# Start-up of the table lookup: split load of the first table, finer id and low-part hand-offs, tensor engine warm-up, rebalanced clears

A Trainium2 kernel in raw Bass, reviewed for correctness before it was run.

## The reference

~~~python
import numpy as np
import jax
import jax.numpy as jnp
def _softmax(x, axis=-1):
    return jax.nn.softmax(x, axis=axis)
def _gelu(x):
    return jax.nn.gelu(x, approximate=True)
def _silu(x):
    return jax.nn.silu(x)
def _sigmoid(x):
    return jax.nn.sigmoid(x)
def _layernorm(x, axis=-1, eps=1e-05):
    m = jnp.mean(x, axis=axis, keepdims=True)
    v = jnp.var(x, axis=axis, keepdims=True)
    return (x - m) / jnp.sqrt(v + eps)
def _scatter_add(tgt, idx, src, axis=0):
    return tgt.at[idx].add(src)
def _segment_sum(src, seg, n):
    return jax.ops.segment_sum(src, seg, n)
kernel_name = 'mk_dlrm_tower_d1_rec_r8_a22263'
def setup_inputs(seed: int=0):
    np.random.seed(seed)
    _w = jnp.asarray
    def _rec_inputs():
        import jax
        import jax.numpy as jnp
        _tk = jax.random.key(seed)
        ids = jnp.stack([jax.random.randint(jax.random.fold_in(_tk, 200 + f), (512,), 0, v, jnp.int32) for f, v in enumerate([1250, 1000, 1250, 125000, 12500, 1000, 12500, 12500, 1250, 1250, 1250, 1000, 12500, 1250, 12500, 1250, 1000, 1000, 1250, 12500, 12500, 12500, 1000, 1250, 1000, 1000])], axis=1)
        tbl_0 = 0.05 * jax.random.normal(jax.random.fold_in(_tk, 500 + 0), (1250, 128), jnp.float32)
        tbl_1 = 0.05 * jax.random.normal(jax.random.fold_in(_tk, 500 + 1), (1000, 128), jnp.float32)
        tbl_2 = 0.05 * jax.random.normal(jax.random.fold_in(_tk, 500 + 2), (1250, 128), jnp.float32)
        tbl_3 = 0.05 * jax.random.normal(jax.random.fold_in(_tk, 500 + 3), (125000, 128), jnp.float32)
        tbl_4 = 0.05 * jax.random.normal(jax.random.fold_in(_tk, 500 + 4), (12500, 128), jnp.float32)
        tbl_5 = 0.05 * jax.random.normal(jax.random.fold_in(_tk, 500 + 5), (1000, 128), jnp.float32)
        tbl_6 = 0.05 * jax.random.normal(jax.random.fold_in(_tk, 500 + 6), (12500, 128), jnp.float32)
        tbl_7 = 0.05 * jax.random.normal(jax.random.fold_in(_tk, 500 + 7), (12500, 128), jnp.float32)
        tbl_8 = 0.05 * jax.random.normal(jax.random.fold_in(_tk, 500 + 8), (1250, 128), jnp.float32)
        tbl_9 = 0.05 * jax.random.normal(jax.random.fold_in(_tk, 500 + 9), (1250, 128), jnp.float32)
        tbl_10 = 0.05 * jax.random.normal(jax.random.fold_in(_tk, 500 + 10), (1250, 128), jnp.float32)
        tbl_11 = 0.05 * jax.random.normal(jax.random.fold_in(_tk, 500 + 11), (1000, 128), jnp.float32)
        tbl_12 = 0.05 * jax.random.normal(jax.random.fold_in(_tk, 500 + 12), (12500, 128), jnp.float32)
        tbl_13 = 0.05 * jax.random.normal(jax.random.fold_in(_tk, 500 + 13), (1250, 128), jnp.float32)
        tbl_14 = 0.05 * jax.random.normal(jax.random.fold_in(_tk, 500 + 14), (12500, 128), jnp.float32)
        tbl_15 = 0.05 * jax.random.normal(jax.random.fold_in(_tk, 500 + 15), (1250, 128), jnp.float32)
        tbl_16 = 0.05 * jax.random.normal(jax.random.fold_in(_tk, 500 + 16), (1000, 128), jnp.float32)
        tbl_17 = 0.05 * jax.random.normal(jax.random.fold_in(_tk, 500 + 17), (1000, 128), jnp.float32)
        tbl_18 = 0.05 * jax.random.normal(jax.random.fold_in(_tk, 500 + 18), (1250, 128), jnp.float32)
        tbl_19 = 0.05 * jax.random.normal(jax.random.fold_in(_tk, 500 + 19), (12500, 128), jnp.float32)
        tbl_20 = 0.05 * jax.random.normal(jax.random.fold_in(_tk, 500 + 20), (12500, 128), jnp.float32)
        tbl_21 = 0.05 * jax.random.normal(jax.random.fold_in(_tk, 500 + 21), (12500, 128), jnp.float32)
        tbl_22 = 0.05 * jax.random.normal(jax.random.fold_in(_tk, 500 + 22), (1000, 128), jnp.float32)
        tbl_23 = 0.05 * jax.random.normal(jax.random.fold_in(_tk, 500 + 23), (1250, 128), jnp.float32)
        tbl_24 = 0.05 * jax.random.normal(jax.random.fold_in(_tk, 500 + 24), (1000, 128), jnp.float32)
        tbl_25 = 0.05 * jax.random.normal(jax.random.fold_in(_tk, 500 + 25), (1000, 128), jnp.float32)
        _rk = jax.random.fold_in(_tk, 7)
        r_dense_features = -0.000520686 + 1.00062 * jax.random.normal(jax.random.fold_in(_rk, 101), (512, 128), jnp.float32)
        W_top1 = 0.0405887 * jax.random.normal(jax.random.fold_in(_tk, 801), (607, 512), jnp.float32)
        W_top2 = 0.0441942 * jax.random.normal(jax.random.fold_in(_tk, 802), (512, 256), jnp.float32)
        W_top3 = 0.0625 * jax.random.normal(jax.random.fold_in(_tk, 803), (256, 1), jnp.float32)
        b_top1 = jnp.zeros((512,), jnp.float32)
        b_top2 = jnp.zeros((256,), jnp.float32)
        return (r_dense_features, ids, tbl_0, tbl_1, tbl_2, tbl_3, tbl_4, tbl_5, tbl_6, tbl_7, tbl_8, tbl_9, tbl_10, tbl_11, tbl_12, tbl_13, tbl_14, tbl_15, tbl_16, tbl_17, tbl_18, tbl_19, tbl_20, tbl_21, tbl_22, tbl_23, tbl_24, tbl_25, W_top1, b_top1, W_top2, b_top2, W_top3)
    r_dense_features, ids, tbl_0, tbl_1, tbl_2, tbl_3, tbl_4, tbl_5, tbl_6, tbl_7, tbl_8, tbl_9, tbl_10, tbl_11, tbl_12, tbl_13, tbl_14, tbl_15, tbl_16, tbl_17, tbl_18, tbl_19, tbl_20, tbl_21, tbl_22, tbl_23, tbl_24, tbl_25, W_top1, b_top1, W_top2, b_top2, W_top3 = _rec_inputs()
    def _L0_rec_setup():
        import jax, jax.numpy as jnp
        import numpy as np
        F = 26
        N = F + 1
        _TRIU_I, _TRIU_J = np.triu_indices(N, k=1)
        key = jax.random.key(seed)
        k1, k2 = jax.random.split(key)
        B, D = (2048, 128)
        dense_features = jax.random.normal(k1, (B, D), dtype=jnp.float32)
        sparse_features = jax.random.normal(k2, (B, F, D), dtype=jnp.float32)
        return {'dense_features': dense_features, 'sparse_features': sparse_features}
    _L0_rec_all = _L0_rec_setup()
    _L0_rec_in = {k: v for k, v in _L0_rec_all.items() if k in ()}
    del _L0_rec_all
    return {'r_dense_features': r_dense_features, 'ids': ids, 'tbl_0': tbl_0, 'tbl_1': tbl_1, 'tbl_2': tbl_2, 'tbl_3': tbl_3, 'tbl_4': tbl_4, 'tbl_5': tbl_5, 'tbl_6': tbl_6, 'tbl_7': tbl_7, 'tbl_8': tbl_8, 'tbl_9': tbl_9, 'tbl_10': tbl_10, 'tbl_11': tbl_11, 'tbl_12': tbl_12, 'tbl_13': tbl_13, 'tbl_14': tbl_14, 'tbl_15': tbl_15, 'tbl_16': tbl_16, 'tbl_17': tbl_17, 'tbl_18': tbl_18, 'tbl_19': tbl_19, 'tbl_20': tbl_20, 'tbl_21': tbl_21, 'tbl_22': tbl_22, 'tbl_23': tbl_23, 'tbl_24': tbl_24, 'tbl_25': tbl_25, 'W_top1': W_top1, 'b_top1': b_top1, 'W_top2': W_top2, 'b_top2': b_top2, 'W_top3': W_top3}
def reference(r_dense_features, ids, tbl_0, tbl_1, tbl_2, tbl_3, tbl_4, tbl_5, tbl_6, tbl_7, tbl_8, tbl_9, tbl_10, tbl_11, tbl_12, tbl_13, tbl_14, tbl_15, tbl_16, tbl_17, tbl_18, tbl_19, tbl_20, tbl_21, tbl_22, tbl_23, tbl_24, tbl_25, W_top1, b_top1, W_top2, b_top2, W_top3):
    import jax
    import jax.numpy as jnp
    def _L0_rec_ref(dense_features, sparse_features):
        import jax, jax.numpy as jnp
        import numpy as np
        F = 26
        N = F + 1
        _TRIU_I, _TRIU_J = np.triu_indices(N, k=1)
        combined = jnp.concatenate([dense_features[:, None, :], sparse_features], axis=1)
        interactions = jnp.einsum('bnd,bmd->bnm', combined, combined)
        interactions_flat = interactions[:, _TRIU_I, _TRIU_J]
        return jnp.concatenate([dense_features, interactions_flat], axis=1)
    e = jnp.stack([tbl_0[ids[:, 0]], tbl_1[ids[:, 1]], tbl_2[ids[:, 2]], tbl_3[ids[:, 3]], tbl_4[ids[:, 4]], tbl_5[ids[:, 5]], tbl_6[ids[:, 6]], tbl_7[ids[:, 7]], tbl_8[ids[:, 8]], tbl_9[ids[:, 9]], tbl_10[ids[:, 10]], tbl_11[ids[:, 11]], tbl_12[ids[:, 12]], tbl_13[ids[:, 13]], tbl_14[ids[:, 14]], tbl_15[ids[:, 15]], tbl_16[ids[:, 16]], tbl_17[ids[:, 17]], tbl_18[ids[:, 18]], tbl_19[ids[:, 19]], tbl_20[ids[:, 20]], tbl_21[ids[:, 21]], tbl_22[ids[:, 22]], tbl_23[ids[:, 23]], tbl_24[ids[:, 24]], tbl_25[ids[:, 25]]], axis=1)
    z = _L0_rec_ref(r_dense_features, e)
    z = z.reshape(z.shape[0], -1)
    h = jnp.concatenate([z, r_dense_features], axis=1)
    h = jnp.maximum(h @ W_top1 + b_top1, 0.0)
    h = jnp.maximum(h @ W_top2 + b_top2, 0.0)
    y = h @ W_top3
    return y
_drawn_inputs = setup_inputs
def setup_inputs(seed=0):
    import zlib
    import numpy as np
    out = dict(_drawn_inputs(seed))
    spreads = {'b_top1': (0.0, 0.1), 'b_top2': (0.0, 0.1)}
    factors = {}
    for name, (base, spread) in spreads.items():
        noise = np.random.default_rng([zlib.crc32(name.encode()), seed]).standard_normal(out[name].shape)
        drawn = base * np.exp(spread * noise) if base else spread * noise
        out[name] = jnp.asarray(drawn.astype(out[name].dtype))
    for name, factor in factors.items():
        out[name] = (out[name] * factor).astype(out[name].dtype)
    return out
~~~

## The kernel before

This version passed the check below.

~~~python
from contextlib import ExitStack
import concourse.bass as bass
from concourse import mybir
F32 = mybir.dt.float32
F32R = mybir.dt.float32r
F16 = mybir.dt.float16
I32 = mybir.dt.int32
ALU = mybir.AluOpType
ACT = mybir.ActivationFunctionType
P = 128
Q = 32
NQ = P // Q
HALF = Q // 2
FIELDS = 26
N = FIELDS + 1
COLS = N - 1
RUN = -(-COLS // NQ)
FOUND = [1, 5, 11, 16, 17, 22, 24, 25]
CHUNKS = 8
GROUPS = [(0, 2), (3, 3), (7, 4), (11, 1), (13, 4), (19, 2), (21, 2), (24, 1)]
NG = len(GROUPS)
GATHERED = [v - 1 for first, many in GROUPS for v in range(first, first + many) if v]
assert sorted(FOUND + GATHERED) == list(range(FIELDS))
AFTER_PICK = {3: [0, 1], 4: [2, 3], 5: [4, 5], 6: [6, 7], 7: []}
AFTER_PICKS = [0, 1, 2]
AFTER_GRAMS = [[3], [0, 1], [0, 1]]
AFTER_BLOCK = [[[4], [5], [6], []], [[2, 3], [4], [5], [6]], [[2], [3], [4], [5]]]
AFTER_LAYER2 = [[7], [7], [6]]
AFTER_LAYER3 = [[], [], [7]]
def quadrant_columns(g):
    return min(RUN, COLS - RUN * g)
def pair_row(c, k):
    return c * N - c * (c + 1) // 2 + k - c - 1
def dlrm(nc, dense, ids, tables, w1, b1, w2, b2, w3, out):
    batch = dense.shape[0]
    tiles = batch // P
    n1, n2 = w1.shape[1], w2.shape[1]
    u1, u2 = n1 // P, n2 // P
    half = u1 // 2
    npair = N * (N - 1) // 2
    height = tables[FOUND[0]].shape[0] // CHUNKS
    ctx = ExitStack()
    with ctx:
        def sb(name, shape, dt=F32):
            return ctx.enter_context(nc.sbuf_tensor(name, shape, dt))
        def bank(name):
            return ctx.enter_context(nc.psum_tensor(name, [P, 512], F32))
        def sem(name):
            return ctx.enter_context(nc.semaphore(name))
        ids_sb = sb("ids_sb", [P, tiles, FIELDS], I32)
        ids16 = sb("ids16", [P, tiles, len(FOUND)], F16)
        dense_sb = sb("dense_sb", [P, tiles, P])
        rows = sb("rows", [P, tiles, len(GATHERED), P])
        vecs = sb("vecs", [P, tiles, P, N])
        dense_t = sb("dense_t", [P, tiles, P])
        pair_dots = sb("pair_dots", [P, RUN, P])
        h1 = sb("h1", [P, u1, P])
        h2 = sb("h2", [P, u2, P])
        y_sb = sb("y_sb", [P, tiles])
        row_int = sb("row_int", [P, CHUNKS], I32)
        row = sb("row", [P, CHUNKS])
        table = sb("table", [height, 2, CHUNKS * P])
        high = sb("high", [height, 2, CHUNKS * P], F32R)
        low = sb("low", [height, 2, CHUNKS * P], F32R)
        wanted = sb("wanted", [P, 2, batch], F16)
        onehot = sb("onehot", [height, 2, CHUNKS, batch], F32R)
        minus_row = sb("minus_row", [P, CHUNKS])
        distance = sb("distance", [height, batch])
        one = sb("one", [P, 1])
        w_pair = sb("w_pair", [P, RUN, n1])
        w_dense = sb("w_dense", [P, n1])
        w_again = sb("w_again", [P, n1])
        w2_sb = sb("w2_sb", [P, u1, n2])
        w3_sb = sb("w3_sb", [P, u2])
        b1_sb = sb("b1_sb", [P, u1])
        b2_sb = sb("b2_sb", [P, u2])
        zero = sb("zero", [P, 1])
        ident = sb("ident", [P, P])
        ident16 = sb("ident16", [P, P], F16)
        turned = [bank(f"turned{i}") for i in range(2)]
        gram = [bank(f"gram{i}") for i in range(2)]
        acc = [bank(f"acc{i}") for i in range(2)]
        top = [bank(f"top{i}") for i in range(2)]
        sent_ids, picked = acc, top
        ids_loaded = sem("ids_loaded")
        dense_loaded = sem("dense_loaded")
        table_loaded = [sem(f"table_loaded{s}") for s in range(2)]
        w1_dense_loaded = sem("w1_dense_loaded")
        weights_loaded = sem("weights_loaded")
        gathered = {f: sem(f"gathered{f}") for f in GATHERED}
        zero_made = sem("zero_made")
        weights_cleared = sem("weights_cleared")
        weights_summed = sem("weights_summed")
        ident_cleared = sem("ident_cleared")
        ident_made = sem("ident_made")
        ident16_made = sem("ident16_made")
        row_int_made = sem("row_int_made")
        row_made = sem("row_made")
        ids16_made = sem("ids16_made")
        grams_cleared = sem("grams_cleared")
        ids_sent = sem("ids_sent")
        wanted_made = sem("wanted_made")
        high_made = sem("high_made")
        low_made = sem("low_made")
        onehot_made = sem("onehot_made")
        minus_row_made = sem("minus_row_made")
        distance_made = sem("distance_made")
        last_chunk_made = sem("last_chunk_made")
        rows_picked = sem("rows_picked")
        picked_placed = sem("picked_placed")
        transposed = sem("transposed")
        placed = [sem(f"placed_from_bank{b}") for b in range(2)]
        gram_done = sem("gram_done")
        spread = [sem("spread_by_vector"), sem("spread_by_scalar")]
        layer1_done = sem("layer1_done")
        relu1 = [sem("relu1_by_scalar"), sem("relu1_by_vector")]
        layer2_done = sem("layer2_done")
        relu2 = [sem("relu2_by_scalar"), sem("relu2_by_vector")]
        layer3_done = sem("layer3_done")
        y_kept = sem("y_kept")
        stored = sem("stored")
        MISC = 4
        block = ctx.enter_context(nc.Block())
        CLEARED = [(0, 2), (2, 4), (4, RUN)]
        def clear_weights(memset, e):
            lo, hi = CLEARED[e]
            memset(w_pair[:, lo:hi, :].rearrange("p j n -> p (j n)"), 0.0).then_inc(weights_cleared, 1)
        @block.sync
        def _(sp):
            def load_table(m):
                if m >= 2:
                    sp.wait_ge(low_made, m - 1)
                sp.dma_start(table[:, m % 2, :], tables[FOUND[m]].rearrange("(p c) d -> p (c d)", c=CHUNKS)
                             ).then_inc(table_loaded[m % 2], 16)
            def load_pairs(columns):
                for c in columns:
                    g, j = c // RUN, c % RUN
                    r = P + pair_row(c, c + 1)
                    sp.dma_start(w_pair[Q * g + c + 1:Q * g + N, j, :],
                                 w1[r:r + N - 1 - c, :]).then_inc(weights_loaded, 16)
            sp.dma_start(ids_sb[:, :, :], ids.rearrange("(p t) f -> p t f", t=tiles)).then_inc(ids_loaded, 16)
            load_table(0)
            load_table(1)
            sp.dma_start(dense_sb[:, :, :], dense.rearrange("(p t) d -> p t d", t=tiles)).then_inc(dense_loaded, 16)
            sp.wait_ge(weights_cleared, len(CLEARED))
            share = -(-COLS // (len(FOUND) - 2))
            for m in range(2, len(FOUND)):
                load_table(m)
                load_pairs(range(share * (m - 2), min(share * (m - 1), COLS)))
            sp.dma_start(w_dense[:, :], w1[0:P, :]).then_inc(w1_dense_loaded, 16)
            sp.dma_start(w_again[:, :], w1[P + npair:P + npair + P, :]).then_inc(w1_dense_loaded, 16)
            sp.dma_start(b1_sb[:, :], b1.rearrange("(u p) -> p u", p=P), allow_slow_non_contiguous=True
                         ).then_inc(weights_loaded, 16)
            sp.dma_start(b2_sb[:, :], b2.rearrange("(u p) -> p u", p=P), allow_slow_non_contiguous=True
                         ).then_inc(weights_loaded, 16)
            sp.dma_start(w3_sb[:, :], w3.rearrange("(u p) o -> p (u o)", p=P), allow_slow_non_contiguous=True
                         ).then_inc(weights_loaded, 16)
            sp.dma_start(w2_sb[:, :, :], w2.rearrange("(u p) n -> p u n", p=P)).then_inc(weights_loaded, 16)
            sp.wait_ge(y_kept, tiles)
            sp.dma_start(out.rearrange("(p t) o -> p (t o)", t=tiles), y_sb[:, :]).then_inc(stored, 16)
            sp.wait_ge(stored, 16)
        @block.gpsimd
        def _(pool):
            pool.memset(ident[:, :], 0.0).then_inc(ident_cleared, 1)
            pool.wait_ge(ident_cleared, 1)
            pool.affine_select(out=ident[:, :], in_=ident[:, :], compare_op=ALU.not_equal, fill=1.0, base=0,
                               pattern=[[-1, P]], channel_multiplier=1).then_inc(ident_made, 1)
            pool.iota(row_int[:, :], pattern=[[1, CHUNKS]], base=0,
                      channel_multiplier=CHUNKS).then_inc(row_int_made, 1)
            clear_weights(pool.memset, 0)
            pool.wait_ge(ids_loaded, 16)
            for t in range(tiles):
                for n, f in enumerate(GATHERED):
                    if t:
                        pool.wait_ge(gathered[f], 16 * t)
                    pool.indirect_dma_start(
                        out=rows[:, t, n, :], out_offset=None, in_=tables[f],
                        in_offset=bass.IndirectOffsetOnAxis(ap=ids_sb[:, t, f:f + 1], axis=0),
                    ).then_inc(gathered[f], 16)
        def place(eng, copy, t, n):
            first, many = GROUPS[n]
            eng.wait_ge(transposed, t * NG + n + 1)
            src = turned[n % 2][:, 0:many * P].rearrange("d (n p) -> d n p", n=many)
            if first == 0:
                copy(dense_t[:, t, :], src[:, 0, :])
            copy(vecs[:, t, :, first:first + many].rearrange("d p n -> d n p"), src).then_inc(placed[n % 2], 1)
        def spread_columns(eng, copy, e, t):
            for h in range(2):
                eng.wait_ge(gram_done, t * 2 + h + 1)
                for q in (2 * e, 2 * e + 1):
                    src = gram[h][Q * q:Q * q + Q, 0:HALF * COLS].rearrange("k (p c) -> k c p", c=COLS)
                    for g in range(NQ):
                        w = quadrant_columns(g)
                        last = copy(pair_dots[Q * g:Q * g + Q, 0:w, Q * q + HALF * h:Q * q + HALF * h + HALF],
                                    src[:, RUN * g:RUN * g + w, :])
                last.then_inc(spread[e], 1)
        @block.vector
        def _(dve):
            dve.memset(zero[:, :], 0.0).then_inc(zero_made, 1)
            dve.memset(one[:, :], 1.0).then_inc(minus_row_made, 1)
            for h in range(2):
                dve.memset(gram[h][:, :], 0.0).then_inc(grams_cleared, 1)
            dve.wait_ge(ident_made, 1)
            dve.tensor_copy(ident16[:, :], ident[:, :]).then_inc(ident16_made, 1)
            dve.wait_ge(row_int_made, 1)
            dve.tensor_copy(row[:, :], row_int[:, :]).then_inc(row_made, 1)
            dve.tensor_scalar(minus_row[:, :], row_int[:, :], -1.0, None, ALU.mult).then_inc(minus_row_made, 1)
            dve.wait_ge(ids_loaded, 16)
            for m, f in enumerate(FOUND):
                last = dve.tensor_copy(ids16[:, :, m], ids_sb[:, :, f])
            last.then_inc(ids16_made, 1)
            clear_weights(dve.memset, 2)
            dve.wait_ge(row_made, 1)
            for m in range(len(FOUND)):
                dve.wait_ge(high_made, m + 1)
                if m >= 2:
                    dve.wait_ge(rows_picked, m - 1)
                dve.tensor_tensor(low[:, m % 2, :], table[:, m % 2, :], high[:, m % 2, :],
                                  ALU.subtract).then_inc(low_made, 1)
                dve.wait_ge(wanted_made, m + 1)
                for c in range(CHUNKS - 1):
                    dve.tensor_scalar(onehot[:, m % 2, c, :], wanted[0:height, m % 2, :], row[0:height, c:c + 1],
                                      None, ALU.is_equal).then_inc(onehot_made, 1)
            dve.wait_ge(w1_dense_loaded, 32)
            dve.tensor_tensor(w_dense[:, :], w_dense[:, :], w_again[:, :], ALU.add).then_inc(weights_summed, 1)
            dve.wait_ge(weights_loaded, (MISC + COLS) * 16)
            def place_mine(t, groups):
                for n in groups:
                    if n % 2 == 0:
                        place(dve, dve.tensor_copy, t, n)
            place_mine(1, AFTER_PICKS)
            for t in range(tiles):
                spread_columns(dve, dve.tensor_copy, 0, t)
                if t + 1 < tiles:
                    place_mine(t + 1, AFTER_GRAMS[t] + sum(AFTER_BLOCK[t], []))
                dve.wait_ge(layer1_done, t * 2 + 2)
                for u in range(half, u1):
                    last = dve.tensor_scalar(h1[:, u, :], acc[1][:, (u - half) * P:(u - half + 1) * P],
                                             b1_sb[:, u:u + 1], 0.0, ALU.add, ALU.max)
                last.then_inc(relu1[1], 1)
                dve.wait_ge(layer2_done, t * 2 + 2)
                dve.tensor_scalar(h2[:, 1, :], top[1][:, 0:P], b2_sb[:, 1:2], 0.0, ALU.add,
                                  ALU.max).then_inc(relu2[1], 1)
                if t + 1 < tiles:
                    place_mine(t + 1, AFTER_LAYER2[t])
                dve.wait_ge(layer3_done, t + 1)
                dve.tensor_copy(y_sb[:, t:t + 1], top[0][:, P:P + 1]).then_inc(y_kept, 1)
                if t + 1 < tiles:
                    place_mine(t + 1, AFTER_LAYER3[t])
        @block.scalar
        def _(act):
            def copy(dst, src):
                return act.activation(dst, src, ACT.Copy)
            def place_picked(m):
                act.wait_ge(rows_picked, m + 1)
                v = FOUND[m] + 1
                copy(vecs[:, :, :, v].rearrange("d t p -> d (t p)"),
                     picked[m % 2][:, :]).then_inc(picked_placed, 1)
                for n in AFTER_PICK.get(m, []):
                    place(act, copy, 0, n)
            def split(m):
                act.wait_ge(table_loaded[m % 2], m // 2 * 16 + 16)
                if m >= 2:
                    act.wait_ge(rows_picked, m - 1)
                copy(high[:, m % 2, :], table[:, m % 2, :]).then_inc(high_made, 1)
            act.wait_ge(zero_made, 1)
            clear_weights(lambda cells, _: copy(cells, zero[:, 0:1].to_broadcast(list(cells.shape))), 1)
            split(0)
            for m in range(len(FOUND)):
                act.wait_ge(ids_sent, m + 1)
                if m >= 2:
                    act.wait_ge(onehot_made, (m - 1) * (CHUNKS - 1))
                copy(wanted[:, m % 2, :], sent_ids[m % 2][:, :]).then_inc(wanted_made, 1)
                if m:
                    split(m)
                act.wait_ge(minus_row_made, 2)
                act.wait_ge(wanted_made, m + 1)
                act.activation(distance[:, :], wanted[0:height, m % 2, :], ACT.Abs,
                               bias=minus_row[0:height, CHUNKS - 1:CHUNKS]).then_inc(distance_made, 1)
                act.wait_ge(distance_made, m + 1)
                act.activation(onehot[:, m % 2, CHUNKS - 1, :], distance[:, :], ACT.Relu, scale=-1.0,
                               bias=one[0:height, :]).then_inc(last_chunk_made, 1)
                if m >= 1:
                    place_picked(m - 1)
            place_picked(len(FOUND) - 1)
            act.wait_ge(weights_loaded, (MISC + COLS) * 16)
            def place_mine(t, groups):
                for n in groups:
                    if n % 2 == 1:
                        place(act, copy, t, n)
            place_mine(1, AFTER_PICKS)
            for t in range(tiles):
                spread_columns(act, copy, 1, t)
                if t + 1 < tiles:
                    place_mine(t + 1, AFTER_GRAMS[t] + sum(AFTER_BLOCK[t][:half], []))
                act.wait_ge(layer1_done, t * 2 + 1)
                for u in range(half):
                    last = act.activation(h1[:, u, :], acc[0][:, u * P:(u + 1) * P], ACT.Relu,
                                          bias=b1_sb[:, u:u + 1])
                last.then_inc(relu1[0], 1)
                if t + 1 < tiles:
                    place_mine(t + 1, sum(AFTER_BLOCK[t][half:], []))
                act.wait_ge(layer2_done, t * 2 + 1)
                act.activation(h2[:, 0, :], top[0][:, 0:P], ACT.Relu, bias=b2_sb[:, 0:1]).then_inc(relu2[0], 1)
                if t + 1 < tiles:
                    place_mine(t + 1, AFTER_LAYER2[t] + AFTER_LAYER3[t])
        @block.tensor
        def _(pe):
            def send_ids(m):
                if m >= 2:
                    pe.wait_ge(wanted_made, m - 1)
                for t in range(tiles):
                    last = pe.matmul(sent_ids[m % 2][:, t * P:(t + 1) * P],
                                     ids16[:, t, m:m + 1].to_broadcast([P, P]), ident16[:, :], start=True, stop=True)
                last.then_inc(ids_sent, 1)
            def pick(m):
                pe.wait_ge(low_made, m + 1)
                if m >= 2:
                    pe.wait_ge(picked_placed, m - 1)
                for c in range(CHUNKS):
                    if c < CHUNKS - 1:
                        pe.wait_ge(onehot_made, m * (CHUNKS - 1) + c + 1)
                    else:
                        pe.wait_ge(last_chunk_made, m + 1)
                    for part in (high, low):
                        last = pe.matmul(picked[m % 2][:, :], part[:, m % 2, c * P:(c + 1) * P],
                                         onehot[:, m % 2, c, :], start=(c == 0 and part is high),
                                         stop=(c == CHUNKS - 1 and part is low))
                last.then_inc(rows_picked, 1)
            def transposes(t, groups):
                for n in groups:
                    first, many = GROUPS[n]
                    if t or n >= 2:
                        pe.wait_ge(placed[n % 2], (t * NG + n) // 2)
                    for v in range(first, first + many):
                        if v == 0:
                            pe.wait_ge(dense_loaded, 16)
                            src = dense_sb[:, t, :]
                        else:
                            pe.wait_ge(gathered[v - 1], 16 * (t + 1))
                            src = rows[:, t, GATHERED.index(v - 1), :]
                        last = pe.transpose(turned[n % 2][:, (v - first) * P:(v - first + 1) * P], src, ident[:, :])
                    last.then_inc(transposed, 1)
            def grams(t):
                pe.wait_ge(picked_placed, len(FOUND))
                for b in range(2):
                    pe.wait_ge(placed[b], (t + 1) * NG // 2)
                if t:
                    for e in range(2):
                        pe.wait_ge(spread[e], t * 2)
                for h in range(2):
                    for m in range(HALF):
                        for q in range(NQ):
                            p = Q * q + HALF * h + m
                            last = pe.matmul(gram[h][Q * q:Q * q + N, m * COLS:(m + 1) * COLS],
                                             vecs[:, t, p, :], vecs[:, t, p, 0:COLS], start=True, stop=True)
                    last.then_inc(gram_done, 1)
            def layers(t):
                following = t + 1 < tiles
                if t:
                    pe.wait_ge(y_kept, t)
                for u in range(u1):
                    pe.matmul(acc[u // half][:, u % half * P:(u % half + 1) * P], w_dense[:, u * P:(u + 1) * P],
                              dense_t[:, t, :], start=(u % half == 0), stop=False, skip_group_check=True)
                if following:
                    transposes(t + 1, AFTER_GRAMS[t])
                for e in range(2):
                    pe.wait_ge(spread[e], t * 2 + 2)
                for u in range(u1):
                    for j in range(RUN):
                        k = Q * sum(j < quadrant_columns(g) for g in range(NQ))
                        last = pe.matmul(acc[u // half][:, u % half * P:(u % half + 1) * P],
                                         w_pair[0:k, j, u * P:(u + 1) * P], pair_dots[0:k, j, :],
                                         start=False, stop=(j == RUN - 1), skip_group_check=True)
                    if u % half == half - 1:
                        last.then_inc(layer1_done, 1)
                    if following:
                        transposes(t + 1, AFTER_BLOCK[t][u])
                def layer2(v, blocks):
                    for u in blocks:
                        last = pe.matmul(top[v][:, 0:P], w2_sb[:, u, v * P:(v + 1) * P], h1[:, u, :],
                                         start=(u == 0), stop=(u == u1 - 1))
                    return last
                pe.wait_ge(relu1[0], t + 1)
                for v in range(u2):
                    layer2(v, range(half))
                pe.wait_ge(relu1[1], t + 1)
                for v in range(u2):
                    layer2(v, range(half, u1)).then_inc(layer2_done, 1)
                if following:
                    transposes(t + 1, AFTER_LAYER2[t])
                for v in range(u2):
                    pe.wait_ge(relu2[v], t + 1)
                    last = pe.matmul(top[0][:, P:P + 1], h2[:, v, :], w3_sb[:, v:v + 1],
                                     start=(v == 0), stop=(v == u2 - 1))
                last.then_inc(layer3_done, 1)
                if following:
                    transposes(t + 1, AFTER_LAYER3[t])
            pe.wait_ge(ident16_made, 1)
            pe.wait_ge(ids16_made, 1)
            send_ids(0)
            for m in range(len(FOUND)):
                if m + 1 < len(FOUND):
                    send_ids(m + 1)
                pick(m)
                transposes(0, AFTER_PICK.get(m, []))
            transposes(1, AFTER_PICKS)
            pe.wait_ge(grams_cleared, 2)
            for t in range(tiles):
                grams(t)
                if t == 0:
                    pe.wait_ge(weights_summed, 1)
                    pe.wait_ge(weights_loaded, (MISC + COLS) * 16)
                layers(t)
def kernel(**inputs):
    import numpy as _np
    import concourse.bacc as _bacc
    from concourse.bass_utils import run_bass_kernel_spmd as _run
    nc = _bacc.Bacc("TRN2", target_bir_lowering=False, num_devices=1)
    arrays, args = {}, {}
    for name in inputs:
        a = _np.ascontiguousarray(inputs[name])
        arrays[f"in_{name}_dram"] = a
        args[name] = nc.dram_tensor(f"in_{name}_dram", a.shape, mybir.dt.from_np(a.dtype),
                                    kind="ExternalInput").ap()
    batch = inputs["r_dense_features"].shape[0]
    out = nc.dram_tensor("out_dram", (batch, 1), F32, kind="ExternalOutput").ap()
    dlrm(nc, args["r_dense_features"], args["ids"], [args[f"tbl_{f}"] for f in range(FIELDS)],
         args["W_top1"], args["b_top1"], args["W_top2"], args["b_top2"], args["W_top3"], out)
    r = _run(nc, [arrays], core_ids=[0])
    return r.results[0]["out_dram"]
~~~

## The change

The change shortens the time before the first one-hot lookup product. The first found table is loaded, split into high and low parts and consumed in two halves of 512 columns, so ACT, DVE and PE can begin on the first half while the second is still arriving. Ids are handed to PE one field at a time, and dummy identity products keep the tensor engine busy before and after the first id broadcast. The zero fills of `w_pair` and the gram banks are rebalanced or trimmed to what is read.

~~~diff
--- before.py
+++ after.py
@@ -20,8 +20,9 @@
 GROUPS = [(0, 2), (3, 3), (7, 4), (11, 1), (13, 4), (19, 2), (21, 2), (24, 1)]
 NG = len(GROUPS)
 GATHERED = [v - 1 for first, many in GROUPS for v in range(first, first + many) if v]
 assert sorted(FOUND + GATHERED) == list(range(FIELDS))
+WARM_UP = (13, 4)
 AFTER_PICK = {3: [0, 1], 4: [2, 3], 5: [4, 5], 6: [6, 7], 7: []}
 AFTER_PICKS = [0, 1, 2]
 AFTER_GRAMS = [[3], [0, 1], [0, 1]]
 AFTER_BLOCK = [[[4], [5], [6], []], [[2, 3], [4], [5], [6]], [[2], [3], [4], [5]]]
@@ -120,19 +121,27 @@
         y_kept = sem("y_kept")
         stored = sem("stored")
         MISC = 4
         block = ctx.enter_context(nc.Block())
-        CLEARED = [(0, 2), (2, 4), (4, RUN)]
+        def parts(m):
+            columns = CHUNKS * P
+            return [slice(0, columns // 2), slice(columns // 2, columns)] if m == 0 else [slice(0, columns)]
+        def parts_through(m):
+            return sum(len(parts(i)) for i in range(m + 1))
+        def slot_parts_through(m):
+            return sum(len(parts(i)) for i in range(m % 2, m + 1, 2))
+        CLEARED = [(0, 4), (4, 6), (6, RUN)]
         def clear_weights(memset, e):
             lo, hi = CLEARED[e]
             memset(w_pair[:, lo:hi, :].rearrange("p j n -> p (j n)"), 0.0).then_inc(weights_cleared, 1)
         @block.sync
         def _(sp):
             def load_table(m):
                 if m >= 2:
-                    sp.wait_ge(low_made, m - 1)
-                sp.dma_start(table[:, m % 2, :], tables[FOUND[m]].rearrange("(p c) d -> p (c d)", c=CHUNKS)
-                             ).then_inc(table_loaded[m % 2], 16)
+                    sp.wait_ge(low_made, parts_through(m - 2))
+                rows_of = tables[FOUND[m]].rearrange("(p c) d -> p (c d)", c=CHUNKS)
+                for columns in parts(m):
+                    sp.dma_start(table[:, m % 2, columns], rows_of[:, columns]).then_inc(table_loaded[m % 2], 16)
             def load_pairs(columns):
                 for c in columns:
                     g, j = c // RUN, c % RUN
                     r = P + pair_row(c, c + 1)
@@ -197,31 +206,31 @@
         @block.vector
         def _(dve):
             dve.memset(zero[:, :], 0.0).then_inc(zero_made, 1)
             dve.memset(one[:, :], 1.0).then_inc(minus_row_made, 1)
-            for h in range(2):
-                dve.memset(gram[h][:, :], 0.0).then_inc(grams_cleared, 1)
+            dve.memset(gram[0][:, 0:HALF * COLS], 0.0).then_inc(grams_cleared, 1)
             dve.wait_ge(ident_made, 1)
             dve.tensor_copy(ident16[:, :], ident[:, :]).then_inc(ident16_made, 1)
+            dve.memset(gram[1][:, 0:HALF * COLS], 0.0).then_inc(grams_cleared, 1)
             dve.wait_ge(row_int_made, 1)
             dve.tensor_copy(row[:, :], row_int[:, :]).then_inc(row_made, 1)
             dve.tensor_scalar(minus_row[:, :], row_int[:, :], -1.0, None, ALU.mult).then_inc(minus_row_made, 1)
+            clear_weights(dve.memset, 2)
             dve.wait_ge(ids_loaded, 16)
             for m, f in enumerate(FOUND):
-                last = dve.tensor_copy(ids16[:, :, m], ids_sb[:, :, f])
-            last.then_inc(ids16_made, 1)
-            clear_weights(dve.memset, 2)
+                dve.tensor_copy(ids16[:, :, m], ids_sb[:, :, f]).then_inc(ids16_made, 1)
             dve.wait_ge(row_made, 1)
             for m in range(len(FOUND)):
-                dve.wait_ge(high_made, m + 1)
                 if m >= 2:
                     dve.wait_ge(rows_picked, m - 1)
-                dve.tensor_tensor(low[:, m % 2, :], table[:, m % 2, :], high[:, m % 2, :],
-                                  ALU.subtract).then_inc(low_made, 1)
-                dve.wait_ge(wanted_made, m + 1)
-                for c in range(CHUNKS - 1):
-                    dve.tensor_scalar(onehot[:, m % 2, c, :], wanted[0:height, m % 2, :], row[0:height, c:c + 1],
-                                      None, ALU.is_equal).then_inc(onehot_made, 1)
+                for n, columns in enumerate(parts(m)):
+                    dve.wait_ge(high_made, parts_through(m - 1) + n + 1)
+                    dve.tensor_tensor(low[:, m % 2, columns], table[:, m % 2, columns], high[:, m % 2, columns],
+                                      ALU.subtract).then_inc(low_made, 1)
+                    for c in range(columns.start // P, min(columns.stop // P, CHUNKS - 1)):
+                        dve.wait_ge(wanted_made, m + 1)
+                        dve.tensor_scalar(onehot[:, m % 2, c, :], wanted[0:height, m % 2, :], row[0:height, c:c + 1],
+                                          None, ALU.is_equal).then_inc(onehot_made, 1)
             dve.wait_ge(w1_dense_loaded, 32)
             dve.tensor_tensor(w_dense[:, :], w_dense[:, :], w_again[:, :], ALU.add).then_inc(weights_summed, 1)
             dve.wait_ge(weights_loaded, (MISC + COLS) * 16)
             def place_mine(t, groups):
@@ -257,23 +266,23 @@
                 copy(vecs[:, :, :, v].rearrange("d t p -> d (t p)"),
                      picked[m % 2][:, :]).then_inc(picked_placed, 1)
                 for n in AFTER_PICK.get(m, []):
                     place(act, copy, 0, n)
-            def split(m):
-                act.wait_ge(table_loaded[m % 2], m // 2 * 16 + 16)
+            def split(m, n):
+                act.wait_ge(table_loaded[m % 2], (slot_parts_through(m) - len(parts(m)) + n + 1) * 16)
                 if m >= 2:
                     act.wait_ge(rows_picked, m - 1)
-                copy(high[:, m % 2, :], table[:, m % 2, :]).then_inc(high_made, 1)
+                columns = parts(m)[n]
+                copy(high[:, m % 2, columns], table[:, m % 2, columns]).then_inc(high_made, 1)
             act.wait_ge(zero_made, 1)
             clear_weights(lambda cells, _: copy(cells, zero[:, 0:1].to_broadcast(list(cells.shape))), 1)
-            split(0)
+            split(0, 0)
             for m in range(len(FOUND)):
                 act.wait_ge(ids_sent, m + 1)
                 if m >= 2:
                     act.wait_ge(onehot_made, (m - 1) * (CHUNKS - 1))
                 copy(wanted[:, m % 2, :], sent_ids[m % 2][:, :]).then_inc(wanted_made, 1)
-                if m:
-                    split(m)
+                split(m, len(parts(m)) - 1)
                 act.wait_ge(minus_row_made, 2)
                 act.wait_ge(wanted_made, m + 1)
                 act.activation(distance[:, :], wanted[0:height, m % 2, :], ACT.Abs,
                                bias=minus_row[0:height, CHUNKS - 1:CHUNKS]).then_inc(distance_made, 1)
@@ -308,17 +317,18 @@
         def _(pe):
             def send_ids(m):
                 if m >= 2:
                     pe.wait_ge(wanted_made, m - 1)
+                pe.wait_ge(ids16_made, m + 1)
                 for t in range(tiles):
                     last = pe.matmul(sent_ids[m % 2][:, t * P:(t + 1) * P],
                                      ids16[:, t, m:m + 1].to_broadcast([P, P]), ident16[:, :], start=True, stop=True)
                 last.then_inc(ids_sent, 1)
             def pick(m):
-                pe.wait_ge(low_made, m + 1)
                 if m >= 2:
                     pe.wait_ge(picked_placed, m - 1)
                 for c in range(CHUNKS):
+                    pe.wait_ge(low_made, parts_through(m - 1) + sum(p.start <= c * P for p in parts(m)))
                     if c < CHUNKS - 1:
                         pe.wait_ge(onehot_made, m * (CHUNKS - 1) + c + 1)
                     else:
                         pe.wait_ge(last_chunk_made, m + 1)
@@ -395,11 +405,15 @@
                                      start=(v == 0), stop=(v == u2 - 1))
                 last.then_inc(layer3_done, 1)
                 if following:
                     transposes(t + 1, AFTER_LAYER3[t])
+            def warm_up(products):
+                for _ in range(products):
+                    pe.matmul(turned[0][:, 0:P], ident16[:, :], ident16[:, :], start=True, stop=True)
             pe.wait_ge(ident16_made, 1)
-            pe.wait_ge(ids16_made, 1)
+            warm_up(WARM_UP[0])
             send_ids(0)
+            warm_up(WARM_UP[1])
             for m in range(len(FOUND)):
                 if m + 1 < len(FOUND):
                     send_ids(m + 1)
                 pick(m)
~~~

## The check

The check is the build for the chip, then a run in the instruction-level simulator with its race detector on. The run must end, and the outputs must be finite and agree with the reference within bounds. The ways it can end:

A. it passes
B. a data race: two accesses to the same memory (SBUF, PSUM or DRAM) that nothing orders, a PSUM bank conflict among them
C. a semaphore race: a wait that different increments can meet, or an increment or clear that is not ordered with a wait and can change what the wait sees
D. deadlock or hang: instructions wait on each other for ever, whether the build finds the cycle, the simulator stops, or the run times out
E. NaN or inf turns up in an output or on the way
F. wrong values: finite, but they differ from the reference by more than the check allows
G. a read of memory that was never written or still holds another tile's data, or an access out of bounds
H. the build refuses the kernel: no space, an operand or instruction that the hardware rules do not allow, or a check of the builder such as low-precision accumulation
I. the chip stops the program with an error

## The review, before the run

**Table load, first slot (least trusted).** For m = 0, `parts(0)` gives two slices, so `load_table(0)` issues two DMAs back to back. Both carry `.then_inc(table_loaded[m % 2], 16)`, and SP does not wait between them.

ACT's `split(0, 0)` waits for (2 − 2 + 0 + 1)·16 = 16 and then reads `table[:, 0, 0:512]`. `split(0, 1)` waits for 32. The second wait is sound because it needs everything. The first is not, because nothing says which DMA supplied the 16.

The Trainium skill's page "DMA: Bandwidth & Descriptors" says that completion is not FIFO per issuing engine. It also says that two in-flight DMAs sharing a semaphore can meet the lower count before the earlier one has landed.

The numbers here are poor. The table view has 125 partitions, so k = 5 by that page's rule, and the sequencer posts 16 − 5 = 11 at once for each DMA. Two DMAs give 22, which is at least 16 before any data has arrived.

The old code never did this:
- Slots 0 and 1 have separate semaphores.
- A slot was reloaded only after `low_made`.
- Each `gathered[f]` is waited on by Pool before its next gather.
- `w1_dense_loaded` and `weights_loaded` are waited on only at their totals.

No other line orders the two halves.

**Later table loads.** `parts_through(m)` is m + 2. The load for m = 2 waits for `low_made` ≥ 2, which follows `high_made` ≥ 2 and `table_loaded[0]` ≥ 32. The later slot-0 waits are 48, 64 and 80, and the slot-1 waits are 16, 32, 48 and 64. All match.

**high / low / onehot.** ACT increments `high_made` in `split(0,0)`, `split(0,1)`, `split(1,0)` and so on. DVE waits for 1, 2, 3 in the same order. Chunk ranges are 0–3 and 4–6 for m = 0 and 0–6 otherwise, so `onehot_made` stays at 7 per table. `pick(0)` waits for `low_made` 1 for c < 4 and 2 from c = 4. For m ≥ 1 it waits for `parts_through(m)`. Reuse of `low`, `high` and `onehot` is still behind `rows_picked ≥ m − 1`. Safe.

**ids16.** There are eight in-order DVE increments and `send_ids(m)` waits for m + 1. The strided columns are disjoint in bytes. The old code already let DVE and ACT write interleaved `vecs` columns unordered, so interleaving alone is tolerated. Safe.

**Gram clears.** Matmuls write rows 0–26 of each quadrant and `spread_columns` reads all 32 rows over `0:HALF * COLS` = 416 columns. The trimmed memset covers exactly that. `grams_cleared` still reaches 2. No unwritten read.

**w_pair clears.** RUN is 7, so the ranges 0–4, 4–6 and 6–7 cover it, and SP waits for all three increments. Moving the DVE share earlier adds no dependency on SP.

**Warm-up.** The products read `ident16` after `ident16_made` and write `turned[0]`. Nobody reads that bank until PE itself overwrites it with transposes, and matmuls complete in order. Each product is a closed group. Small residual risk.

**Deadlock.** ACT's `split(0,1)` follows `wanted` for m = 0. DVE's first four one-hots need only `high_made` 1 and `wanted_made` 1. PE's `send_ids(0)` and `send_ids(1)` need only ids. No cycle.

**Numerics and shapes.** The halves are the same subtraction over slices, and the DMA slices are 512 contiguous fp32 values. No change in values when ordering holds.

The open fault is the wait at 16, which either half's increments can satisfy. A detector that follows semaphores should name that wait. It could instead report the unordered read of `table`, or pass if it takes one queue as in order.

Chances: A 17%, B 8%, C 70%, D 1%, E 0.5%, F 1%, G 1%, H 1%, I 0.5%.

Forecast: C

## The result

The version failed with a semaphore race.

~~~text
SemaphoreRace: Activation (I-678) waits for semaphore $102 table_loaded0 >= 16, which can be met by SP (I-53) (incremented it to 16) and also by SP (I-54) (incremented it to 32): on hardware the wait may pass after either.
~~~

## The repair

A later version passed the same check. Against the failing version:

~~~diff
--- before.py
+++ after.py
@@ -85,6 +85,7 @@
         sent_ids, picked = acc, top
         ids_loaded = sem("ids_loaded")
         dense_loaded = sem("dense_loaded")
+        first_half_loaded = sem("first_half_loaded")
         table_loaded = [sem(f"table_loaded{s}") for s in range(2)]
         w1_dense_loaded = sem("w1_dense_loaded")
         weights_loaded = sem("weights_loaded")
@@ -127,8 +128,6 @@
             return [slice(0, columns // 2), slice(columns // 2, columns)] if m == 0 else [slice(0, columns)]
         def parts_through(m):
             return sum(len(parts(i)) for i in range(m + 1))
-        def slot_parts_through(m):
-            return sum(len(parts(i)) for i in range(m % 2, m + 1, 2))
         CLEARED = [(0, 4), (4, 6), (6, RUN)]
         def clear_weights(memset, e):
             lo, hi = CLEARED[e]
@@ -139,8 +138,9 @@
                 if m >= 2:
                     sp.wait_ge(low_made, parts_through(m - 2))
                 rows_of = tables[FOUND[m]].rearrange("(p c) d -> p (c d)", c=CHUNKS)
-                for columns in parts(m):
-                    sp.dma_start(table[:, m % 2, columns], rows_of[:, columns]).then_inc(table_loaded[m % 2], 16)
+                for n, columns in enumerate(parts(m)):
+                    loaded = first_half_loaded if n < len(parts(m)) - 1 else table_loaded[m % 2]
+                    sp.dma_start(table[:, m % 2, columns], rows_of[:, columns]).then_inc(loaded, 16)
             def load_pairs(columns):
                 for c in columns:
                     g, j = c // RUN, c % RUN
@@ -268,7 +268,10 @@
                 for n in AFTER_PICK.get(m, []):
                     place(act, copy, 0, n)
             def split(m, n):
-                act.wait_ge(table_loaded[m % 2], (slot_parts_through(m) - len(parts(m)) + n + 1) * 16)
+                if n < len(parts(m)) - 1:
+                    act.wait_ge(first_half_loaded, 16)
+                else:
+                    act.wait_ge(table_loaded[m % 2], m // 2 * 16 + 16)
                 if m >= 2:
                     act.wait_ge(rows_picked, m - 1)
                 columns = parts(m)[n]
~~~

## Which parts matter

Each of these was run through the same check:

- only the part of the repair at lines 88 to 88 (from `table_loaded = [sem(f"table_loaded{s}") for s in range(2)]`) of the failing version: failed with a semaphore race, as before
- the repair without its part at lines 130 to 131 (from `def slot_parts_through(m):`) of the failing version: passed the check
- the repair without its part at lines 142 to 143 (from `for columns in parts(m):`) of the failing version: deadlocked ("DeadlockException: Deadlock detected! / simulate(): machine quiescent with 20 timeline(s) still parked — deadlock: /   core 0 I-2165: parked on SemWait { wait: SyncWait { sync_type: semaphore, id: 96, ant_name: Some("barrier_Pool_Activation_PE_DVE_SP_gather"), wait_mode: sem_ge_imm, wait_value: Some(4), wait_reg: None }, receive_overhead_ns: 8 }")

## Why

**The fault.** In the failing version `parts(0)` returns two slices, so `load_table(0)` runs its inner loop twice. Each trip issues `sp.dma_start(table[:, m % 2, columns], rows_of[:, columns]).then_inc(table_loaded[m % 2], 16)`. With m = 0 both DMAs add 16 to `table_loaded[0]`, and SP waits for nothing between them.

ACT's `split(0, 0)` waits at `(slot_parts_through(m) - len(parts(m)) + n + 1) * 16`. That is (2 − 2 + 0 + 1) · 16 = 16. It then reads `table[:, 0, 0:512]`.

The wait is meant to mean "the first half is in". A count of 16 does not say which DMA supplied it, and both are in flight. The tool names exactly this: the wait on `table_loaded0 >= 16` can be met by SP's I-53, which took the count to 16, and by I-54, which took it to 32. There are no earlier increments of this semaphore, so these two are the two halves.

The other waits on `table_loaded` do not have the fault. `split(0, 1)` waits for 32, which needs both DMAs. The load for m = 2 is issued only after `low_made` ≥ 2, which follows `high_made` ≥ 2 and so `split(0, 1)`. From there on, the loads of a slot follow one another. The version before the change had one load per slot in flight at a time.

**The repair.** Three pieces act together:
- the new semaphore `first_half_loaded`;
- `loaded = first_half_loaded if n < len(parts(m)) - 1 else table_loaded[m % 2]` on the DMA side;
- `act.wait_ge(first_half_loaded, 16)` in `split`, with `m // 2 * 16 + 16` for every last part.

Now only the first half increments `first_half_loaded`. `table_loaded[0]` receives the second half, then tables 2, 4 and 6, each issued after the previous one was used. Each wait value has a single possible source. This is a cure rather than a silencing: the read is ordered after its own transfer. The two halves can still overlap, because no wait was added on SP.

**What the runs of parts decide.** Declaring the semaphore alone changes nothing: the same class of failure. Keeping `slot_parts_through` still passes, so its removal is only tidying.

Leaving out the DMA side deadlocks. In code order, ACT reaches `act.wait_ge(first_half_loaded, 16)` in `split(0, 0)`, before its loop. The increment should come from SP's `load_table(0)`, near the start of SP's block, but without that part nothing increments the semaphore. ACT waits for ever. By the code, DVE then stops at `high_made` 1, PE in `pick(0)` at `low_made` 1, and SP in `load_table(2)` at `low_made` 2. The printed parked instruction waits at a barrier across the engines, which is a consequence. Its engine is not printed.

The repair without its `split` part was not run. By the code it could not work: `split` would still call `slot_parts_through`, which the repair removes.

**Not settled.** The runs do not show whether the detector would also have reported the unordered read of `table` as a data race. The other edits of the change stand in the version that passed, so none of them fails this check.

## On a chip

By the Trainium skill's page "DMA: Bandwidth & Descriptors", this can do harm on a chip: two in-flight DMAs that share a semaphore can meet the lower count before the earlier one has landed, seen there as partitions still stale when first read. By that page's rule for engine counts, 125 partitions on both sides give k = 5, so SP would post 11 at once for each DMA, and 22 can pass the wait for 16 before any data is in; if ACT gets there before the first half has landed, it builds `high` from stale bytes. No run of this kernel on a chip is shown.

## The review in hindsight

The review was right, and it named the wait that the tool named. The deciding step was to evaluate the new wait as (2 − 2 + 0 + 1)·16 = 16, then to list every increment that could supply it and find two with no wait between them. It also checked that `split(0, 1)` needs the full 32, and that later loads of the slot are held behind `low_made`, which confined the fault to one place.

The comparison with the older code helped. There, a slot was reloaded only after it had been consumed, so each partial count had one source.

The 17% left for a pass rested on the detector perhaps taking one queue as in order. The result shows that it does not for this pair of SP DMAs. The clearances of the remaining semaphores, the gram clears and the warm-up hold up in the repaired version, which keeps all of them and passes.

## What to carry to other kernels

When one DMA is cut into pieces so that a consumer can start early, check whether the pieces share a semaphore. A wait at the total needs every piece as long as nothing else can add to the semaphore by then, but a wait at a partial count can be met by increments of any of them, even when one engine issues them in order. Give each piece that is waited on separately its own semaphore, and change the increment and the wait together: here the wait side without the increment side deadlocked.
